# A change to a kernel

A Trainium2 kernel in raw Bass. Each change is traced through the code before it is run; then its result is given, and at the end why.

## The inputs

From the reference program:

~~~python
kernel_name = 'mk_conv_attn_hybrid_d2_conv_nchw512_r4_dbc99f'
~~~

The reference program's inputs, by name, type and shape:

~~~text
x: float32 [16, 128, 28, 28]
L0_conv_dw_w: float32 [128, 1, 3, 3]
L0_conv_dw_b: float32 [128]
L0_conv_bn1_g: float32 [128]
L0_conv_bn1_b: float32 [128]
L0_conv_bn1_m: float32 [128]
L0_conv_bn1_v: float32 [128]
L0_conv_pw_w: float32 [128, 128, 1, 1]
L0_conv_pw_b: float32 [128]
L0_conv_bn2_g: float32 [128]
L0_conv_bn2_b: float32 [128]
L0_conv_bn2_m: float32 [128]
L0_conv_bn2_v: float32 [128]
L1_attn_Wq: float32 [128, 128]
L1_attn_Wk: float32 [128, 128]
L1_attn_Wv: float32 [128, 128]
L1_ffn_Wr: float32 [128, 8]
L1_ffn_W1: float32 [8, 128, 512]
L1_ffn_b1: float32 [8, 512]
L1_ffn_W2: float32 [8, 512, 128]
L1_ffn_b2: float32 [8, 128]
~~~

## The kernel

This version passes the check below. Parts that the changes do not touch are left out, as marked.

~~~python
from contextlib import ExitStack
import concourse.bass as bass
from concourse import mybir
F32 = mybir.dt.float32
F16 = mybir.dt.float16
BF16 = mybir.dt.bfloat16
I32 = mybir.dt.int32
U32 = mybir.dt.uint32
ALU = mybir.AluOpType
ACT = mybir.ActivationFunctionType
AX = mybir.AxisListType
P = 128
IMAGES, SIDE = 16, 28
L = SIDE * SIDE
HALF = L // 2
TOKENS = IMAGES * L
TT, NT = 112, 7
PAD = SIDE + 2
TAPS = 9
PARTS, GROUP_CHANNELS = 4, 32
PLANE = PAD * PAD
EPS = 1e-5
BELOW_QK = 0.25 - 2.0 ** -26
GROUP = 4
DW_THRESH, PW_THRESH = 4.0, 0.001
V_THRESH = 0.3
E, HID = 8, 512
FC = HID // P
WSCALE = 64.0
TILE = 256
REGION = TOKENS + TILE
TILES = (2 * TOKENS + E * (TILE - 1)) // TILE
LEAST_TILES = 2 * TOKENS // TILE
XROWS = E * REGION + (TILES - LEAST_TILES + 1) * TILE
ROW = 2 * P + 6
FULL = L // P
REST = L - FULL * P
REST_AT = {10: (0, 8), 12: (8, 13), 15: (13, 16)}
SKIP = 1.0e6
MAXT = TOKENS // TILE + 1
BANK = 512
DEEP = 4
EARLY_IMAGES = 13
EARLY = -(-(2 * EARLY_IMAGES * L - E * (TILE - 1)) // TILE)
LATE = TILES - EARLY
HELD = IMAGES - 1
assert REST_AT[EARLY_IMAGES - 1][1] == EARLY_IMAGES and FULL == NT - 1
# ... lines 48 to 57 stand in the diff
TAKE = 16
STORE_DEEP = STORE_BATCHES * DEEP
HELD_AT = (0,)
LATE_TABLES_AT = 14
LATE_PARTS = 6
PADS_AT = 30
POOL_CONSTS, FIRST_CONSTS = 30, 5
W_LOADS = 16
GELU_HALF = FC // 2
WEIGHTS_AT = {1: (0, 1, 2, 3), 2: (4, 5), 3: (6, 7)}
FIRST_WEIGHTS = 4
HIGH_AT = {2: (0, 1, 2, 3), 3: (4, 5), 4: (6, 7)}
HIGH_OF = {n: k for k, ns in HIGH_AT.items() for n in ns}
LOADS_AT = {0: (0, 1, 2, 3), 1: (4, 5), 2: (6, 7)}
SPARE_AT = 4
CHANNEL_PARAMETERS = ("dw_b", "pw_b", "bn1_g", "bn1_b", "bn1_m", "bn1_v", "bn2_g", "bn2_b", "bn2_m", "bn2_v")
GN = 2 * NT
LOGITS = NT * P
NORMS = 2 * NT + 1
STEPS = IMAGES + 3
OVER_FIRST = (IMAGES * L - 2 * E * HID) // L
assert max(WEIGHTS_AT) < OVER_FIRST + 3 < 10
LOOP_FROM, LOOP_TO = 10, IMAGES - 2
SUM_PARTS = 7
DVE_STEPS = {"x": 4, "norm": 7, "z": 15}
def build(nc, a, out):
    xs16 = nc.dram_tensor("dispatched_rows", (XROWS, ROW), F16, kind="Internal").ap()
    xs = xs16.bitcast(U32)
    ys = nc.dram_tensor("expert_rows", (2 * TOKENS, P), F32, kind="Internal").ap()
    planes = nc.dram_tensor("conv_planes", (2, 2, P, PLANE), F16, kind="Internal").ap()
    x_img = a["x"].rearrange("b c h w -> b c (h w)")
    out_img = out.rearrange("b c h w -> b c (h w)")
    with ExitStack() as ctx:
# ... lines 91 to 99 left out
        before = sb("before", [P, P], BF16)
        table_warm = sb("table_warm", [P, 1], F32)
        ones = sb("ones", [P, P], BF16)
        causal = sb("causal", [P, TT], BF16)
# ... lines 104 to 119 left out
        xb_x1 = sb("xb_x1", [P, 4 * L], F32)
        xb = xb_x1[:, 0:2 * L].rearrange("p (u l) -> p u l", u=2)
        x1 = xb_x1[:, 2 * L:4 * L].rearrange("p (u l) -> p u l", u=2)
        pad_words = PLANE + PARTS * PLANE
        conv_y = sb("conv_y", [P, pad_words + 3 * L], F32)
# ... lines 125 to 128 left out
        xn64 = conv_y[:, pad_words:pad_words + L]
        h1 = conv_y[:, pad_words + L:pad_words + 2 * L]
        h2 = conv_y[:, pad_words + 2 * L:pad_words + 3 * L]
# ... lines 132 to 147 left out
        xn = part(NT * P)[0:TT, :].rearrange("p (t c) -> p t c", t=NT)
        xt = part(L)
        xf = part(NT * P).rearrange("p (t c) -> p t c", t=NT)
        sq = part(L // 2).bitcast(BF16)
        sk = part(L // 2).bitcast(BF16)
        sv = part(NT * P // 2)[0:TT, :].bitcast(BF16)
        seen_g = sb("seen_g", [P, NT * (L + TT)], BF16)
        seen = seen_g[0:TT, :]
        t2 = part(2 * L).rearrange("p (u l) -> p u l", u=2)
        t2_all = sb("t2_all", [P, IMAGES * L], F32)
        staged = t2_all[:, IMAGES * L - 2 * E * HID:IMAGES * L].rearrange("p (n e h) -> p n e h", n=2, e=E)
# ... lines 159 to 169 left out
        rests = sb("rests", [P, IMAGES * REST], F32)
# ... lines 171 to 175 left out
        over = tbig[:, 1, 0:E * MAXT].rearrange("p (e m) -> p e m", e=E)
        upto = sb("upto", [P, 2 * E, 2 * E], F32)
        region_step = sb("region_step", [P, 2 * E], F32)
        late = sb("late", [P, 5, 2 * E + 1], F32)
        early_base = sb("early_base", [P, E], F32)
        used = sb("used", [P, E + 1], F32)
        tcol = sb("tcol", [P, 4, TILES], F32)
        tile_no = sb("tile_no", [P, TILES], F32)
        tile_row = sb("tile_row", [P, TILES], I32)
        tile_expert = sb("tile_expert", [P, TILES], F32)
        tile_w = sb("tile_w", [P, TILES], I32)
        pad_at = sb("pad_at", [P, E], I32)
        pad_rows = sb("pad_rows", [P, 2, ROW], F16)
        fld = sb("fld", [P, 2, DEEP, 2, 3], F32)
        xrt = sb("xrt", [P, DEEP, 2, TILE], F16)
        ghl = xb_x1[:, 0:2 * FC * TILE].bitcast(F16).rearrange("p (u h k) -> p u h k", u=2, h=2)
        y = conv_y[:, 0:STORE_DEEP * 2 * P].rearrange("p (u s c) -> p u s c", u=STORE_DEEP, s=2)
        mine = sb("mine", [P, 2, DEEP, 2], F32)
        arg = sb("arg", [P, 2, DEEP, 2], F32)
        tanh = sb("tanh", [P, 2, DEEP, 2], F32)
        share = sb("share", [P, 2, DEEP, 2], F32)
        dest = sb("dest", [P, STORE_BATCHES, DEEP, 2], I32)
        w1_place = w1[:, :, :].rearrange("p n c -> p (n c)").bitcast(F32)
        w2_place = w2[:, :, :].rearrange("p n c -> p (n c)").bitcast(F32)
        fetched = p1_area[0:TT, :].rearrange("p (u t k d) -> p u t k d", u=FETCHED, t=NT, k=2)
        behind_y = conv_y[0:TT, STORE_DEEP * 2 * P:STORE_DEEP * 2 * P + 2 * NT * P].rearrange("p (t k d) -> p t k d", t=NT, k=2)
# ... lines 202 to 207 stand in the diff
            "x_loaded_0", "x_loaded_1", "again_0", "again_1", "gstat_ready", "gmean_ready", "gvar_ready", "xn_ready", "xhi_ready", "xlo_ready", "high_out", "plane_out", "stacked_0", "stacked_1", "tile_gate", "plane_gate", "conv_ready",
            "h1_ready", "pwm_ready", "pw_ready", "h2_ready", "x1_ready",
            "stats1_ready", "stats2_ready", "var_ready", "root_ready", "norm_ready",
            "t1_ready", "xn1_ready", "xnt_ready", "xt_ready",
            "q_ready", "k_ready", "v_ready", "sq_ready", "sk_ready", "sv_ready",
            "score_ready", "seen_ready", "tri_ready", "att_ready", "t2_ready", "t2_kept_0", "t2_kept_1",
            "t2t_ready", "logit_read", "xn2_ready", "hi_ready", "lo_ready", "chosen_ready", "rank_ready", "rank_read",
            "rows_ready", "sent_0", "sent_1", "gates", "staged_0", "staged_1", "staged_2", "staged_3", "w_mean", "w_centred", "b1_loaded_2", "b1_loaded_3", "b1_loaded_4", "w_hi_ready", "w_lo_ready",
            "numbers", "tokens_ready", "dve_w", "dve_x", "dve_norm", "dve_z", "dve_tab", "dve_b",
            "dve_early", "early_kept", "tables_early", "tables_late", "pad_ready", "padded",
# ... lines 218 to 224 stand in the diff
            if b < FETCHED:
                return fetched[:, b]
# ... lines 227 to 234 stand in the diff
        PAIRS = IMAGES // 2
        def some(value):
            return not (isinstance(value, int) and value <= 0)
        class Step:
            def __init__(self, k, j, u, held=False):
                self.k, self.j, self.u, self.held = k, j, u, held
            def image(self, d):
                if isinstance(self.k, int) and not 0 <= self.k - d < IMAGES:
                    return None
                if isinstance(self.k, int) and self.held != (d == 4 and self.k - d >= HELD):
                    return None
                return self.k - d, self.j + (self.u - d) // 2, (self.u - d) % 2
            def normed(self):
                return self.image(0) or self.image(2) or self.image(4)
        def held_step(i):
            return Step(i + 4, (i + 4) // 2, i % 2, held=True)
        def steps(eng, body, end=STEPS):
            for k in range(LOOP_FROM):
                body(Step(k, k // 2, k % 2))
            with eng.Fori(LOOP_FROM // 2, LOOP_TO // 2) as j:
                body(Step(2 * j, j, 0))
                body(Step(2 * j + 1, j, 1))
            for k in range(LOOP_TO, end):
                body(Step(k, k // 2, k % 2))
        def chunks(i):
# ... lines 260 to 270 left out
        def table(engine, entries, t, count, most):
            if isinstance(t, int):
                count = min(count, TILES - t)
# ... lines 274 to 278 left out
        def store_uses(b, tiles=TILES):
            return sum(1 for t in range(tiles) if t // DEEP % STORE_BATCHES == b)
# ... lines 281 to 283 left out
        def sum_pair(i):
            return pa if i < COMBINED else psum[(i - COMBINED) % SUM_DEEP]
# ... lines 286 to 290 left out
        def _(sp):
# ... lines 292 to 308 left out
            spare = TILES - LEAST_TILES + 1
# ... lines 310 to 317 left out
            def stack_high(i, j, u):
                if some(64 * j):
                    gate(f"stacked_{u}", 64 * j)
                if some(i - 1):
# ... lines 322 to 336 left out
            def body(step):
# ... lines 338 to 340 left out
                if step.image(3):
# ... lines 342 to 345 left out
                    sp.dma_start(t2_all[:, bass.ds(i * L, L)], t2[:, u, :]).then_inc(S[f"t2_kept_{u}"], 16)
                    sp.dma_start(rests[:, bass.ds(i * REST, REST)], t2[:, u, FULL * P:L]).then_inc(S[f"t2_kept_{u}"], 16)
                    if not isinstance(i, int) or i + 2 < IMAGES:
# ... lines 349 to 352 left out
                if step.image(0) and (not isinstance(step.k, int) or step.k + 2 < IMAGES):
# ... lines 354 to 357 left out
                    sp.wait_ge(S["w_mean"], n + 1)
                    sp.dma_start(staged[P - 1:P, 0, n, :], a["L1_ffn_b1"][n:n + 1]).then_inc(S[f"b1_loaded_{HIGH_OF[n]}"], 16)
                if isinstance(step.k, int):
                    for n in LOADS_AT.get(step.k, ()):
                        stage_weights(n)
                    if step.k == SPARE_AT:
                        pad_spare_tiles()
            steps(sp, body, STEPS - 1)
            sp.wait_ge(S["b2_split"], 2)
            sp.dma_start(b2[0:1, :], b2_tmp[:, 0, :]).then_inc(S["b2_moved"], 16)
            sp.dma_start(b2[1:2, :], b2_tmp[:, 1, :]).then_inc(S["b2_moved"], 16)
            tiles_at = {}
            def take_rows(t):
                count = min(DEEP, TILES - t)
                tiles_at.update(zip(range(t, t + count), table(mybir.EngineType.SP, tile_row, t, count, XROWS - TILE)))
            def load_tile(t):
                q, half = batch_of(t)
                slot = t % DEEP
                if some(2 * (t - DEEP + 1)):
                    sp.wait_ge(S["h_ready"], 2 * (t - DEEP + 1))
                sp.dma_start_transpose(xrt[:, slot, :, :], xs16[bass.ds(tiles_at[t], TILE), 0:2 * P]).then_inc(S[f"xrt_loaded_{slot}"], 16)
                if slot == 0 and some(q - 1):
                    sp.wait_ge(S["dest_ready"], q - 1)
                sp.dma_start(fld[:, half, slot, :, :], xs16[bass.ds(tiles_at[t], TILE), 2 * P:ROW].bitcast(F32).rearrange("(s p) c -> p s c", p=P)).then_inc(S[f"fields_{half}"], 16)
            def place_pad(e):
                if e == 0:
# ... lines 384 to 395 stand in the diff
            take_rows(0)
            for t in range(AHEAD):
                load_tile(t)
            body(Step(STEPS - 1, (STEPS - 1) // 2, (STEPS - 1) % 2))
            for t in range(AHEAD, TILES):
                if PADS_AT <= t < PADS_AT + E:
                    place_pad(t - PADS_AT)
                if t == EARLY:
                    sp.wait_ge(S["sent_0"], sent_before(IMAGES, None))
                    sp.wait_ge(S["sent_1"], sent_before(IMAGES + 1, None))
                    sp.wait_ge(S["padded"], 16 * (E + spare))
# ... lines 407 to 433 stand in the diff
            done = [0]
            def const(ins):
                done[0] += 1
                ins.then_inc(S["pool_const"], 1)
            def settle():
                pool.wait_ge(S["pool_const"], done[0])
            ga = group_avg[:].rearrange("p (g r) -> p g r", r=GROUP)
            const(G.memset(group_avg[:], 1.0 / GROUP))
            const(G.memset(st[:], 0.0))
            const(G.memset(var[:], 1.0))
            settle()
            const(G.affine_select(out=ga, in_=ga, compare_op=ALU.is_ge, fill=0.0, base=0, pattern=[[-GROUP, P // GROUP], [0, GROUP]], channel_multiplier=1))
            settle()
            const(G.affine_select(out=ga, in_=ga, compare_op=ALU.is_ge, fill=0.0, base=GROUP - 1, pattern=[[GROUP, P // GROUP], [0, GROUP]], channel_multiplier=-1))
            assert done[0] == FIRST_CONSTS, done
            const(G.memset(plane[:, :, :], 0.0))
            const(G.memset(ident[:], 0.0))
            const(G.memset(upto[:], 1.0))
            const(G.memset(region_step[:], float(REGION)))
            const(G.memset(ident16[:], 0.0))
            const(G.memset(before[:], 1.0))
            const(G.memset(causal[:], 1.0))
            const(G.memset(ones[:], 1.0))
            const(G.memset(avg_all[:], 1.0 / P))
            const(G.memset(two_rows[:], 1.0))
            const(G.memset(below_qk[:], -BELOW_QK))
# ... lines 460 to 468 left out
            const(G.affine_select(out=causal[:], in_=causal[:], compare_op=ALU.is_ge, fill=0.0, base=0, pattern=[[1, TT]], channel_multiplier=-1))
# ... lines 470 to 473 left out
            const(G.iota(tile_no[:], [[1, TILES]], base=0, channel_multiplier=0, allow_small_or_imprecise_dtypes=True))
# ... lines 475 to 488 left out
            number(G.affine_select(out=token[:, 0:FULL], in_=token[:, 0:FULL], compare_op=ALU.is_ge, fill=0.0, base=TT - 1, pattern=[[-REST, FULL]], channel_multiplier=-1))
            number(G.iota(wrapped[:], [[NT * REST + 1, FULL]], base=1 - L, channel_multiplier=NT, allow_small_or_imprecise_dtypes=True))
            number(G.affine_select(out=wrapped[:], in_=wrapped[:], compare_op=ALU.is_ge, fill=0.0, base=-TT, pattern=[[REST, FULL]], channel_multiplier=1))
            number(G.tensor_tensor(token[:, 0:FULL], token[:, 0:FULL], wrapped[:], ALU.add))
            number(G.iota(token[:, FULL:NT], [[0, 1]], base=NT * (TT - REST) + NT - 1, channel_multiplier=NT, allow_small_or_imprecise_dtypes=True))
            number(G.memset(rest_image[:], 0.0))
            for n in range(1, P // REST):
                number(G.affine_select(out=rest_image[:], in_=rest_image[:], compare_op=ALU.is_ge, fill=float(n * (L - NT * REST)), base=n * REST - 1, pattern=[[0, 1]], channel_multiplier=-1))
# ... lines 497 to 566 left out
            def store_tile(t):
                place, slot = t // DEEP % STORE_BATCHES, t % DEEP
                gate("y_copied", t + 1)
                for s in range(2):
                    if s == 1 and t + 3 < TILES:
                        gate("g_ready", 2 * (t + 3) + 2)
                    pool.indirect_dma_start(
                        ys, bass.IndirectOffsetOnAxis(ap=dest[:, place, slot, s:s + 1].bitcast(U32), axis=0),
                        y[:, t % STORE_DEEP, s, :], None, bounds_check=table_end, oob_is_err=False).then_inc(S[f"stored_{place}"], 16)
            for t in range(TILES):
                for i in range(HELD, IMAGES):
# ... lines 578 to 583 left out
            for i in POOL_SUMS:
                pool.wait_ge(S[f"yl_loaded_{ROW_BUFFER_OF[i]}"], loads_of(i))
                G.tensor_tensor(rows_of(i)[:, :, 0, :], rows_of(i)[:, :, 0, :], rows_of(i)[:, :, 1, :], ALU.add).then_inc(S["ysum_pool"], 1)
        @block.tensor
        def _(pe):
            T = nc.tensor
            pe.wait_ge(S["pool_const"], FIRST_CONSTS)
            def turn_weights():
                pe.wait_ge(S["pool_const"], POOL_CONSTS)
                pe.wait_ge(S["w_loaded"], 16 * W_LOADS)
                for n in range(4):
                    last = T.transpose(pa[:, n * P:(n + 1) * P], w_raw[:, n, :], ident[:])
                last.then_inc(S["w_turned"], 1)
# ... lines 597 to 599 left out
            def group_mean(i):
                if some(i - 2):
# ... lines 602 to 616 left out
            def conv(step, i, j, u, first, end):
# ... lines 618 to 622 left out
                for tap in range(first, end):
                    ky, kx = tap // 3, tap % 3
                    for h in range(2):
                        for g in range(PARTS):
                            last = T.matmul(pa[g * GROUP_CHANNELS:(g + 1) * GROUP_CHANNELS, h * BANK:h * BANK + HALF], tap_w[:, g, tap, :],
                                            stacked_rows[:, u, g, ky + 14 * h:ky + 14 * h + 14, kx:kx + SIDE],
                                            start=(tap == 0), stop=(tap == TAPS - 1), tile_position=(0, g * GROUP_CHANNELS))
                if end == TAPS:
                    last.then_inc(S["conv_ready"], 1)
            def pointwise(step, i):
# ... lines 633 to 638 left out
                for h in range(2):
                    last = T.matmul(pd[:, h * BANK:h * BANK + HALF], pw_masked[:], h1[:, h * HALF:(h + 1) * HALF], start=True, stop=True)
                last.then_inc(S["pw_ready"], 1)
            def turn_x1(step, i, u):
                if isinstance(i, int) and i == 0:
                    pe.wait_ge(S["w_centred"], FIRST_WEIGHTS)
                if some(i):
                    pe.wait_ge(S["sq_ready"], i)
                pe.wait_ge(S["x1_ready"], i + 1)
                for t in range(NT):
                    last = T.transpose(pb[0:TT, t * P:(t + 1) * P], x1[:, u, t * TT:(t + 1) * TT], ident[:])
                last.then_inc(S["t1_ready"], 1)
            def turn_xn(i):
                pe.wait_ge(S["xn1_ready"], i + 1)
                for t in range(NT):
                    last = T.transpose(pb[:, t * P:t * P + TT], xn[:, t, :], ident[0:TT, 0:TT])
                last.then_inc(S["xnt_ready"], 1)
            def project(pair, w, ready):
                for c0, c1 in ((0, BANK), (BANK, L)):
                    last = T.matmul(pair[:, c0:c1], w_t[:, w, :], xt[:, c0:c1], start=True, stop=True)
                last.then_inc(S[ready], 1)
# ... lines 660 to 668 left out
            def values(i):
                if some(i):
                    pe.wait_ge(S["t2_ready"], i)
                pe.wait_ge(S["xt_ready"], i + 1)
                for t in range(NT):
                    last = T.matmul(pc[0:TT, t * P:(t + 1) * P], xt[:, t * TT:(t + 1) * TT], w_t[:, 2, :], start=True, stop=True)
                last.then_inc(S["v_ready"], 1)
            def scores(step, i, ts):
                for t in ts:
                    width = L - t * TT
# ... lines 679 to 689 left out
                    for c0 in range(0, width, BANK):
                        c1 = min(c0 + BANK, width)
                        last = T.matmul(score_pair(t)[0:TT, c0:c1], sk[:, t * TT:(t + 1) * TT], sq[:, t * TT + c0:t * TT + c1], start=True, stop=True)
                    last.then_inc(S["score_ready"], 1)
            def attend(i):
                pe.wait_ge(S["tri_ready"], i + 1)
                pe.wait_ge(S["sv_ready"], i + 1)
                for h in range(2):
                    tiles = [t for t in range(NT) if t * TT < (h + 1) * HALF]
                    for t in tiles:
                        l0 = max(t * TT, h * HALF)
                        last = T.matmul(pc[:, h * BANK + l0 - h * HALF:h * BANK + HALF], sv[:, t * P:(t + 1) * P],
                                        seen[:, t * L + l0:t * L + (h + 1) * HALF], start=(t == 0), stop=(t == tiles[-1]))
                last.then_inc(S["att_ready"], 1)
            def turn_t2(i, u):
                if isinstance(i, int) and i >= IMAGES - 2:
                    pe.wait_ge(S["xn2_ready"], i)
                pe.wait_ge(S["h2_ready"], min(i + 3, IMAGES) if isinstance(i, int) else i + 3)
# ... lines 708 to 716 left out
            def logits(i, u, pair):
                for t in range(FULL):
                    last = T.matmul(pair[:, LOGITS + t * E:LOGITS + (t + 1) * E], t2[:, u, t * P:(t + 1) * P], wr_c[:], start=True, stop=True)
                if chunks(i) > FULL:
                    last = T.matmul(pair[0:height(i, FULL), LOGITS + FULL * E:LOGITS + NT * E], rest_of(i), wr_c[:], start=True, stop=True)
                last.then_inc(S["t2t_ready"], 1)
            def rank(i, pair):
# ... lines 724 to 726 left out
                for t in range(count):
                    last = T.matmul(pair[:, 0:(t + 1) * E].rearrange("p (t e) -> p t e", e=E), ones[:, :],
                                    chosen[:, (t + 1) * E:(t + 2) * E].rearrange("p (k e) -> p k e", k=1).broadcast_to([P, t + 1, E]),
                                    start=False, stop=(t == count - 1))
                last.then_inc(S["rank_ready"], 1)
# ... lines 732 to 777 left out
            def held_t2(i):
                pe.wait_ge(S["h2_ready"], IMAGES)
# ... lines 780 to 791 left out
            def hidden(t):
# ... lines 793 to 795 left out
                for f in range(FC):
                    if f % GELU_HALF == 0 and some(2 * (t - 2) + 1):
                        pe.wait_ge(S["ghl_ready"], 2 * (t - 2) + f // GELU_HALF + 1)
                    for m, (wp, xp) in enumerate(((0, 0), (0, 1), (1, 0))):
                        last = T.matmul(hp[:, f * TILE:(f + 1) * TILE], w1[:, wp, bass.ds(w0 + f * P, P)],
                                        xrt[:, slot, xp, :], start=(m == 0), stop=(m == 2))
                    if f % GELU_HALF == GELU_HALF - 1:
                        last.then_inc(S["h_ready"], 1)
            def output(t):
                w0, c0 = experts[t] * HID, experts[t] * P
                if some(t - 1):
                    pe.wait_ge(S["y_copied"], t - 1)
                pe.wait_ge(S["ghl_ready"], 2 * t + 2)
                for s in range(2):
# ... lines 810 to 812 left out
                    for f in range(FC):
                        for m, (wp, gp) in enumerate(((0, 0), (1, 0), (0, 1))):
                            last = T.matmul(dst, ghl[:, t % 2, gp, f * TILE + s * P:f * TILE + (s + 1) * P],
                                            w2[:, wp, bass.ds(w0 + f * P, P)], start=False, stop=(f == FC - 1 and m == 2))
                last.then_inc(S["y_ready"], 1)
# ... lines 818 to 822 left out
            def turn_sum(i):
                if i <= COMBINED:
                    if some(i):
                        pe.wait_ge(S["o_ready"], i)
                elif i < COMBINED + SUM_DEEP:
                    if i == COMBINED + SUM_DEEP - 1:
                        pe.wait_ge(S["y_copied"], TILES)
                else:
                    pe.wait_ge(S["o_ready"], i + 1 - SUM_DEEP)
                if i in POOL_SUMS:
                    pe.wait_ge(S["ysum_pool"], sums_before(i, POOL_SUMS))
                else:
                    pe.wait_ge(S["ysum_ready"], sums_before(i, VECTOR_SUMS))
                for t in range(NT):
                    last = T.transpose(sum_pair(i)[:, t * P:t * P + TT], rows_of(i)[:, t, 0, :], ident[0:TT, 0:TT])
                last.then_inc(S["yt_ready"], 1)
            take_experts(0, TAKE)
            hidden(0)
            pe.wait_ge(S["t2_ready"], IMAGES)
            hidden(1)
            for t in range(TILES):
                for i in range(HELD, IMAGES):
# ... lines 845 to 849 left out
                if t + 2 < TILES:
                    hidden(t + 2)
                if (t + 3) % TAKE == 0 and t + 3 < TILES:
                    take_experts(t + 3, min(TAKE, TILES - t - 3))
                output(t)
                for i in range(COMBINED):
                    if t == COMBINE_AT + COMBINE_EVERY * i + 2:
                        turn_sum(i)
            for i in range(COMBINED, IMAGES):
                turn_sum(i)
        @block.scalar
        def _(act):
            A = nc.scalar
# ... lines 863 to 872 left out
            def normalise(i, u):
                if some(i):
                    act.wait_ge(S["xlo_ready"], i)
                A.activation(xn64[:, :], xb[:, u, :], ACT.Identity, scale=gs[:, 22:23], bias=shift[:, GN:GN + 1]).then_inc(S["xn_ready"], 1)
            def high_plane(i):
                if some(16 * i):
# ... lines 879 to 884 left out
            def first_relu(i):
                if isinstance(i, int) and i == 0:
                    act.wait_ge(S["consts_ready"], 1)
                if some(i):
# ... lines 889 to 892 left out
            def second_relu(i):
                if some(i):
# ... lines 895 to 898 left out
            def norm_first(ts):
                for t in ts:
                    last = A.activation(xn[:, t, :], pb[0:TT, t * P:(t + 1) * P], ACT.Identity,
                                        scale=rstd[0:TT, t:t + 1], bias=shift[0:TT, t:t + 1])
                last.then_inc(S["xn1_ready"], 1)
            def norm_second(i, pair, ts):
                for t in ts:
                    m = height(i, t)
                    last = A.activation(xf[0:m, t, 0:P - 1], pair[0:m, t * P:t * P + P - 1], ACT.Identity,
                                        scale=rstd[0:m, NT + t:NT + t + 1], bias=shift[0:m, NT + t:NT + t + 1])
                if chunks(i) - 1 in ts:
                    last.then_inc(S["xn2_ready"], 1)
            def copy_xt(i):
                if some(i):
                    act.wait_ge(S["v_ready"], i)
                act.wait_ge(S["xnt_ready"], i + 1)
                A.activation(xt[:, :].rearrange("p (t k) -> p t k", k=TT), pb[:, 0:NT * P].rearrange("p (t k) -> p t k", k=P)[:, :, 0:TT],
                             ACT.Copy).then_inc(S["xt_ready"], 1)
            def see(i, ts):
                for t in ts:
                    if t == 0:
                        if some(i):
                            act.wait_ge(S["att_ready"], i)
                    act.wait_ge(S["score_ready"], i * NT + t + 1)
                    A.activation(seen[:, t * L + t * TT:(t + 1) * L], score_pair(t)[0:TT, 0:L - t * TT], ACT.Sign).then_inc(S["seen_ready"], 1)
            def over_threshold(out_, pair, i, ready, done):
                act.wait_ge(S[ready], i + 1)
                A.activation(out_, pair[:, 0:L], ACT.Relu, bias=below_qk[:, 0:1]).then_inc(S[done], 1)
            def high_rows(i, j, u):
                if some(sent_before(i, j)):
# ... lines 929 to 939 left out
            def body(step):
# ... lines 941 to 949 left out
                if add:
                    if some(add[0]):
# ... lines 952 to 962 left out
                if moe:
                    if some(moe[0]):
# ... lines 965 to 980 left out
            def high_half(t):
                if some(t - 1):
                    act.wait_ge(S["y_ready"], t - 1)
                for h in range(2):
                    act.wait_ge(S["g_ready"], 2 * t + h + 1)
                    A.activation(ghl[:, t % 2, 0, h * 2 * TILE:(h + 1) * 2 * TILE], hidden_half(t, h), ACT.Copy).then_inc(S["g_hi_ready"], 1)
            def gate_tanh(q, half):
                act.wait_ge(S["arg_ready"], q + 1)
                A.activation(tanh[:, half, :, :], arg[:, half, :, :], ACT.Tanh).then_inc(S["tanh_ready"], 1)
            gelu(0)
            high_half(0)
            gate_tanh(0, 0)
            gelu(1)
            high_half(1)
            for t in range(TILES):
                for i in range(HELD, IMAGES):
                    at = HELD_AT[i - HELD]
                    if t == at + 2:
                        deviations(held_step(i))
                    if t == at + 4:
                        act.wait_ge(S["norm_ready"], i + 5)
                        act.wait_ge(S["lo_ready"], i)
                    if at + 4 <= t < at + 8:
                        norm_second(i, pa, range(2 * (t - at - 4), min(2 * (t - at - 3), chunks(i))))
                    if t == at + 8:
                        high_rows(i, i // 2, i % 2)
                if t + 2 < TILES:
                    gelu(t + 2)
                    high_half(t + 2)
# ... lines 1010 to 1020 stand in the diff
            class Chain:
                def __init__(self, name, base):
                    self.name, self.base, self.n = name, base, 0
                def __call__(self, ins, part=None, image=None):
                    ins.then_inc(S[self.name], 1)
                    self.n += 1
                    if part is not None:
                        group_sums(part, image)
                    dve.wait_ge(S[self.name], self.base + self.n)
            def bc_last(ap, n):
                return ap.rearrange("p (t k) -> p t k", k=1).broadcast_to([ap.shape[0], ap.shape[1], n])
            def bc_mid(ap, n):
                return ap.rearrange("p (k e) -> p k e", k=1).broadcast_to([ap.shape[0], n, ap.shape[1]])
            def newton(link, v, r, t0, t1, out_):
                link(V.reciprocal(out_, r))
                link(V.scalar_tensor_tensor(out=t0, in0=out_, scalar=-0.5, in1=out_, op0=ALU.mult, op1=ALU.mult))
                link(V.tensor_tensor(t1, t0, v, ALU.mult))
                link(V.scalar_tensor_tensor(out=out_, in0=t1, scalar=1.5, in1=out_, op0=ALU.add, op1=ALU.mult))
            chan_bn = chan[:, 2:10].rearrange("p (l k) -> p l k", l=2)
            def block_variances():
                dve.wait_ge(S["w_loaded"], 16 * W_LOADS)
                V.tensor_scalar(bn[:, :, 0], chan_bn[:, :, 3], EPS, None, ALU.add).then_inc(S["bn_var"], 1)
            def block_scales():
                link = Chain("dve_set", 0)
                dve.wait_ge(S["bn_root"], 1)
# ... lines 1046 to 1066 left out
            def group_sums(part, image):
# ... lines 1068 to 1074 left out
                elif part == 1:
                    V.bn_stats(gst[:, 6:12], xb[:, u, HALF:L]).then_inc(S["dve_w"], 1)
# ... lines 1077 to 1086 left out
                elif part == 6:
                    dve.wait_ge(S["dve_w"], 3 * i + 3)
                    V.scalar_tensor_tensor(out=gs[:, 9:10], in0=gs[:, 4:5], scalar=float(L // 4), in1=gs[:, 5:6],
                                           op0=ALU.mult, op1=ALU.add).then_inc(S["gstat_ready"], 1)
            def group_variance(i):
                dve.wait_ge(S["gmean_ready"], i + 1)
                V.tensor_scalar(gs[:, 14:15], pc[:, 0:1], 0.25, None, ALU.mult)
                V.tensor_scalar(gs[:, 15:16], pc[:, 1:2], 1.0 / L, EPS, ALU.mult, ALU.add)
# ... lines 1095 to 1097 left out
            def first_stats(pair):
                for t in range(NT):
                    last = V.bn_stats(st[0:TT, 6 * t:6 * t + 6], pair[0:TT, t * P:(t + 1) * P])
                last.then_inc(S["stats1_ready"], 1)
            def second_stats(i, pair):
                for t in range(chunks(i)):
                    m = height(i, t)
                    last = V.bn_stats(st[0:m, 6 * (NT + t):6 * (NT + t) + 6], pair[0:m, t * P:(t + 1) * P])
                last.then_inc(S["stats2_ready"], 1)
# ... lines 1107 to 1118 left out
            def scales(link, step, pair):
# ... lines 1120 to 1135 left out
                V.scalar_tensor_tensor(out=shift[0:TT, 0:NT], in0=ln[0:TT, 0, 0:NT], scalar=-0.5, in1=rstd[0:TT, 0:NT],
                                       op0=ALU.mult, op1=ALU.mult).then_inc(S["norm_ready"], 1)
            def mask_weights(i):
                link = Chain("dve_x", DVE_STEPS["x"] * i)
                dve.wait_ge(S["h1_ready"], i + 1)
                if some(i):
# ... lines 1142 to 1154 left out
            def spikes(out_, in_, i, threshold, ready, done):
                dve.wait_ge(S[ready], i + 1)
                V.tensor_scalar(out_, in_, threshold, None, ALU.is_ge).then_inc(S[done], 1)
            def hide_later(i):
                if some(NT * i + NT):
                    dve.wait_ge(S["seen_ready"], NT * i + NT)
                diag = seen.rearrange("p (t k) -> p t k", k=L + TT)[:, :, 0:TT]
                V.tensor_tensor(diag, diag, bc_mid(causal[0:TT, :], NT), ALU.mult).then_inc(S["tri_ready"], 1)
            def add_attention(i, j, u):
                if some(32 * j):
# ... lines 1165 to 1183 left out
            def route(i, j, u, following, att):
# ... lines 1185 to 1201 left out
                if some(sent_before(i, j)):
# ... lines 1203 to 1207 left out
                link(V.tensor_scalar(token[:, 0:count], token[:, 0:count], float(L), None, ALU.add))
                if count > FULL:
                    V.tensor_scalar(token[:, FULL:NT], token[:, FULL:NT], float(L * (REST_AT[i][1] - REST_AT[i][0] - 1)), None, ALU.add)
# ... lines 1211 to 1234 left out
            def body(step):
                norm, cnv, add, att, moe = (step.image(d) for d in range(5))
                following = step.image(-1) if not isinstance(step.k, int) or step.k + 1 < IMAGES else None
# ... lines 1238 to 1277 left out
                if add:
                    spikes(sv[:, :], pc[0:TT, 0:NT * P], add[0], V_THRESH, "v_ready", "sv_ready")
# ... lines 1280 to 1300 left out
            def tile_experts(link, ends, t0, count, runs):
                ended = tbig[:, 0, 0:count * runs].rearrange("p (t e) -> p t e", e=runs)
                link(V.tensor_tensor(ended, bc_last(tile_no[:, 0:count], runs), bc_mid(ends, count), ALU.is_ge))
                V.tensor_reduce(tile_expert[:, t0:t0 + count], ended, AX.X, ALU.add)
            def tile_rows(link, skips, t0, count, first, runs):
# ... lines 1306 to 1310 left out
                V.tensor_scalar(tile_row[:, t0:t0 + count], tcol[:, 1, 0:count], first, None, ALU.add)
# ... lines 1312 to 1328 left out
            def late_tables(part):
# ... lines 1330 to 1348 left out
                elif part == 5:
                    link(V.tensor_scalar(tcol[:, 2, 0:LATE], tile_expert[:, EARLY:TILES], float(E), -float(E), ALU.is_ge, ALU.mult))
                    link(V.tensor_tensor(tile_expert[:, EARLY:TILES], tile_expert[:, EARLY:TILES], tcol[:, 2, 0:LATE], ALU.add))
                    V.tensor_scalar(tile_w[:, EARLY:TILES], tile_expert[:, EARLY:TILES], float(E - 1), None, ALU.min)
# ... lines 1353 to 1363 left out
            def fields(q, half):
                f = fld[:, half, :, :, :]
                first = q * DEEP
                place, uses = q % STORE_BATCHES, q // STORE_BATCHES
                if some(uses):
                    dve.wait_ge(S[f"stored_{place}"], 32 * DEEP * uses)
                count = min(DEEP, TILES - q * DEEP)
                dve.wait_ge(S[f"fields_{half}"], 8 * DEEP * (q - half) + 16 * count)
                f = f[:, 0:count]
                link = Chain("dve_b", q)
                link(V.tensor_tensor(mine[:, half, 0:count, :], f[:, :, :, 1], bc_last(tile_expert[:, first:first + count], 2), ALU.is_equal))
                V.scalar_tensor_tensor(out=arg[:, half, 0:count, :], in0=mine[:, half, 0:count, :], scalar=0.5, in1=f[:, :, :, 2],
                                       op0=ALU.subtract, op1=ALU.mult).then_inc(S["arg_ready"], 1)
                V.tensor_tensor(dest[:, place, 0:count, :], mine[:, half, 0:count, :], f[:, :, :, 0], ALU.add).then_inc(S["dest_ready"], 1)
            def split(t):
                for h in range(2):
                    dve.wait_ge(S["g_hi_ready"], 2 * t + h + 1)
                    V.tensor_tensor(ghl[:, t % 2, 1, h * 2 * TILE:(h + 1) * 2 * TILE], hidden_half(t, h),
                                    ghl[:, t % 2, 0, h * 2 * TILE:(h + 1) * 2 * TILE], ALU.subtract).then_inc(S["ghl_ready"], 1)
            def gate(q, half):
                dve.wait_ge(S["tanh_ready"], q + 1)
                V.tensor_scalar(share[:, half, :, :], tanh[:, half, :, :], 0.5 / WSCALE, 0.5 / WSCALE, ALU.mult, ALU.add).then_inc(S["gate_ready"], 1)
            def gated(t):
                slot, (q, half) = t % DEEP, batch_of(t)
                dve.wait_ge(S["y_ready"], t + 1)
                if slot == 0:
                    dve.wait_ge(S["gate_ready"], q + 1)
                b0 = (t % 2) * BANK
                V.tensor_tensor(y[:, t % STORE_DEEP, :, :], pd[:, b0:b0 + 2 * P].rearrange("p (s c) -> p s c", s=2),
                                bc_last(share[:, half, slot, :], P), ALU.mult).then_inc(S["y_copied"], 1)
            def sum_rows(i):
                dve.wait_ge(S[f"yl_loaded_{ROW_BUFFER_OF[i]}"], loads_of(i))
                V.tensor_tensor(rows_of(i)[:, :, 0, :], rows_of(i)[:, :, 0, :], rows_of(i)[:, :, 1, :], ALU.add).then_inc(S["ysum_ready"], 1)
# ... lines 1397 to 1405 stand in the diff
            def combine_early(t):
                if t == COMBINE_AT:
                    dve.wait_ge(S["t2_kept_0"], 32 * PAIRS)
                    dve.wait_ge(S["t2_kept_1"], 32 * PAIRS)
                for i in range(COMBINED):
                    at = COMBINE_AT + COMBINE_EVERY * i
                    if t == at:
                        sum_rows(i)
                    if t == at + 2:
                        add_rows(i, 0, SUM_HALF)
                    if t == at + 4:
                        add_rows(i, SUM_HALF, NT)
            fields(0, 0)
            split(0)
            gate(0, 0)
            split(1)
            for t in range(TILES):
                for i in range(HELD, IMAGES):
                    at, step = HELD_AT[i - HELD], held_step(i)
                    norm_link = Chain("dve_norm", DVE_STEPS["norm"] * (i + 4))
                    if t == at + 1:
                        dve.wait_ge(S["t2t_ready"], i + 1)
                        second_stats(i, pa)
                        take_logits(i, pa)
                        variances(norm_link, step)
                    if t == at + 3:
                        norm_link.n = DVE_STEPS["norm"] - 4
                        scales(norm_link, step, pa)
                    if t == at + 4:
                        z_link = route(i, i // 2, i % 2, None, None)
                    if t == at + 9:
                        place(z_link, i, i % 2, pa)
                        low_rows(i, i % 2)
                if LATE_TABLES_AT <= t < LATE_TABLES_AT + LATE_PARTS:
                    late_tables(t - LATE_TABLES_AT)
                gated(t)
                if t % DEEP == 2 and t + 2 < TILES:
                    q, half = batch_of(t + 2)
                    fields(q, half)
                if t + 2 < TILES:
                    split(t + 2)
                if t % DEEP == DEEP - 1 and t + 1 < TILES:
                    q, half = batch_of(t + 1)
                    gate(q, half)
                combine_early(t)
            combine_early(TILES)
            for i in range(COMBINED, COMBINED + SUM_AHEAD):
                sum_rows(i)
            for i in range(COMBINED, IMAGES):
                if i + SUM_AHEAD in VECTOR_SUMS:
                    sum_rows(i + SUM_AHEAD)
                add_rows(i, 0, NT)
_INS = ["x"] + ["L0_conv_" + n for n in ("dw_w", "dw_b", "bn1_g", "bn1_b", "bn1_m", "bn1_v", "pw_w", "pw_b", "bn2_g", "bn2_b", "bn2_m", "bn2_v")] \
    + ["L1_attn_" + n for n in ("Wq", "Wk", "Wv")] + ["L1_ffn_" + n for n in ("Wr", "W1", "b1", "W2", "b2")]
def kernel(**inputs):
    import numpy as _np
    import concourse.bacc as _bacc
    from concourse import mybir as _mybir
    from concourse.bass_utils import run_bass_kernel_spmd as _run
    nc = _bacc.Bacc("TRN2", target_bir_lowering=False, num_devices=1)
    arrays, args = {}, {}
    for name in _INS:
        v = _np.ascontiguousarray(inputs[name])
        arrays[f"in_{name}"] = v
        args[name] = nc.dram_tensor(f"in_{name}", v.shape, _mybir.dt.from_np(v.dtype), kind="ExternalInput").ap()
    shape = tuple(inputs["x"].shape)
    out = nc.dram_tensor("out_0", shape, _mybir.dt.float32, kind="ExternalOutput").ap()
    build(nc, args, out)
    r = _run(nc, [arrays], core_ids=[0])
    return r.results[0]["out_0"]
~~~

## The check

Each version is built for the chip and then run in the instruction-level simulator with its race detector on. The run must end, and the outputs must be finite and agree with the reference within bounds. A version can fail by a data race, a semaphore race, a deadlock, NaN or inf, wrong values, a read of memory that it has not written, or a refusal by the build. The simulator fills memory that was never written with NaN and refuses most reads of bytes that still belong to an earlier tile.

## Change 1, to the kernel above

~~~diff
--- before.py
+++ after.py
@@ -48,10 +48,11 @@
 AHEAD = 4
 KNOWN = -(-((2 * EARLY_IMAGES * L + E * (TILE - 1)) // TILE + 1) // DEEP) * DEEP
 FETCHED = 6
-ROW_BUFFER_OF = (0, 1, 2, 3, 4, 5, 6, 0, 1, 2, 3, 7, 8, 9, 10, 4)
+ROW_BUFFER_OF = (0, 1, 2, 3, 4, 5, 6, 0, 1, 2, 7, 8, 3, 9, 10, 4)
 SUM_DEEP, SUM_AHEAD, SUM_HALF = 4, 2, 4
-COMBINED, COMBINE_AT, COMBINE_EVERY = 4, 92, 3
-FETCH_AT, FETCHED_AMONG = 96, 7
+OUT_BUFFER_OF = (0, 1, 2, 3, 4, 5, 6, 7, 0, 1, 2, 3, 4, 5, 6, 7)
+COMBINED, COMBINE_AT, COMBINE_EVERY = 4, 93, 3
+FETCH_AT, FETCHED_AMONG = 91, 7
 POOL_SUMS = (7, 8, 9, 11, 12, 13)
 VECTOR_SUMS = tuple(i for i in range(IMAGES) if i not in POOL_SUMS)
 STORE_BATCHES = 4
@@ -202,6 +203,7 @@
         over_w1 = w1_place[0:TT, 0:4 * NT * P].rearrange("p (u t k d) -> p u t k d", u=2, t=NT, k=2)
         over_w2 = w2_place[0:TT, 0:4 * NT * P].rearrange("p (u t k d) -> p u t k d", u=2, t=NT, k=2)
         o = seen_g[:, 0:2 * SUM_DEEP * L].bitcast(F32).rearrange("p (u l) -> p u l", u=SUM_DEEP)
+        o_late = xb_x1[:, 0:SUM_DEEP * L].rearrange("p (u l) -> p u l", u=SUM_DEEP)
         S = {n: sem(n) for n in (
             "w_loaded", "dw_loaded", "pool_const", "w_turned", "w_copied", "consts_ready", "bn_var", "bn_root",
             "dve_taps", "taps_ready", "dve_set", "b2_split", "b2_moved",
@@ -218,7 +220,7 @@
             "xrt_loaded_0", "xrt_loaded_1", "xrt_loaded_2", "xrt_loaded_3", "fields_0", "fields_1",
             "h_ready", "g_ready", "g_hi_ready", "ghl_ready", "arg_ready", "tanh_ready", "gate_ready",
             "dest_ready", "y_ready", "y_copied", "stored_0", "stored_1", "stored_2", "stored_3",
-            "yl_loaded_0", "yl_loaded_1", "yl_loaded_2", "yl_loaded_3", "yl_loaded_4", "yl_loaded_5", "yl_loaded_6", "yl_loaded_7", "yl_loaded_8", "yl_loaded_9", "yl_loaded_10", "ysum_ready", "ysum_pool", "yt_ready", "o_ready", "out_0", "out_1", "out_2", "out_3",
+            "yl_loaded_0", "yl_loaded_1", "yl_loaded_2", "yl_loaded_3", "yl_loaded_4", "yl_loaded_5", "yl_loaded_6", "yl_loaded_7", "yl_loaded_8", "yl_loaded_9", "yl_loaded_10", "ysum_ready", "ysum_pool", "yt_ready", "o_ready", "out_0", "out_1", "out_2", "out_3", "out_4", "out_5", "out_6", "out_7",
         )}
         def rows_of(i):
             b = ROW_BUFFER_OF[i]
@@ -227,8 +229,16 @@
             if b == FETCHED:
                 return behind_y
             return over_w1[:, b - 7] if b < 9 else over_w2[:, b - 9]
+        y_img = ys.rearrange("(b p r) d -> b p (r d)", b=IMAGES, p=TT)
+        def load_y(eng, i):
+            eng.dma_start(rows_of(i).rearrange("p t k d -> p (t k d)"), y_img[i]).then_inc(S[f"yl_loaded_{ROW_BUFFER_OF[i]}"], 16)
         def loads_of(i):
             return 16 * ROW_BUFFER_OF[:i + 1].count(ROW_BUFFER_OF[i])
+        def out_of(i):
+            b = OUT_BUFFER_OF[i]
+            return o[:, b, :] if b < SUM_DEEP else o_late[:, b - SUM_DEEP, :]
+        def outs_before(i):
+            return 16 * OUT_BUFFER_OF[:i].count(OUT_BUFFER_OF[i])
         def sums_before(i, owned):
             return sum(1 for n in owned if n <= i)
         block = ctx.enter_context(nc.Block())
@@ -384,12 +394,9 @@
                     sp.wait_ge(S["tables_late"], 1)
                 place = table(mybir.EngineType.SP, pad_at, e, 1, XROWS - TILE)[0]
                 sp.dma_start(xs[bass.ds(place, TILE), :].rearrange("(s p) c -> p s c", p=P), pad_rows[:, :, :].bitcast(U32)).then_inc(S["padded"], 16)
-            y_img = ys.rearrange("(b p r) d -> b p (r d)", b=IMAGES, p=TT)
-            def load_y(i):
-                sp.dma_start(rows_of(i).rearrange("p t k d -> p (t k d)"), y_img[i]).then_inc(S[f"yl_loaded_{ROW_BUFFER_OF[i]}"], 16)
             def store_out(i):
                 sp.wait_ge(S["o_ready"], i + 1)
-                sp.dma_start(out_img[i], o[:, i % SUM_DEEP, :]).then_inc(S[f"out_{i % SUM_DEEP}"], 16)
+                sp.dma_start(out_img[i], out_of(i)).then_inc(S[f"out_{OUT_BUFFER_OF[i]}"], 16)
             sp.wait_ge(S["tables_early"], 1)
             for u in range(2):
                 sp.wait_ge(S[f"sent_{u}"], sent_before(EARLY_IMAGES + (EARLY_IMAGES - u) % 2, None))
@@ -407,27 +414,28 @@
                 if t % DEEP == 0:
                     take_rows(t)
                 load_tile(t)
-                if t == FETCH_AT:
-                    for b in range(STORE_BATCHES):
-                        sp.wait_ge(S[f"stored_{b}"], 32 * store_uses(b, KNOWN))
-                if FETCH_AT <= t < FETCH_AT + FETCHED_AMONG:
-                    load_y(t - FETCH_AT)
-            for i in range(COMBINED):
+            for b in range(STORE_BATCHES):
+                sp.wait_ge(S[f"stored_{b}"], 32 * store_uses(b, KNOWN))
+            for i in range(2):
                 sp.wait_ge(S["yt_ready"], i + 1)
-                load_y(FETCHED_AMONG + i)
-                if i < COMBINED - 1:
-                    store_out(i)
+                load_y(sp, 7 + i)
+                store_out(i)
+            sp.wait_ge(S["yt_ready"], 3)
+            load_y(sp, 9)
             sp.wait_ge(S["h_ready"], 2 * TILES)
-            for i in (11, 12):
-                load_y(i)
-            store_out(COMBINED - 1)
+            load_y(sp, 10)
+            load_y(sp, 11)
+            store_out(2)
+            sp.wait_ge(S["yt_ready"], 4)
+            load_y(sp, 12)
+            store_out(3)
             for b in range(STORE_BATCHES):
                 sp.wait_ge(S[f"stored_{b}"], 32 * store_uses(b))
             sp.wait_ge(S["y_ready"], TILES)
             for i in (13, 14):
-                load_y(i)
+                load_y(sp, i)
             sp.wait_ge(S["yt_ready"], 5)
-            load_y(15)
+            load_y(sp, 15)
         @block.gpsimd
         def _(pool):
             G = nc.gpsimd
@@ -1010,11 +1018,16 @@
                 if t % DEEP == 2 and t + 2 < TILES:
                     q, half = batch_of(t + 2)
                     gate_tanh(q, half)
+                if t == FETCH_AT:
+                    for b in range(STORE_BATCHES):
+                        act.wait_ge(S[f"stored_{b}"], 32 * store_uses(b, KNOWN))
+                if FETCH_AT <= t < FETCH_AT + FETCHED_AMONG:
+                    load_y(act, t - FETCH_AT)
             for i in range(COMBINED, IMAGES):
                 act.wait_ge(S["o_ready"], i + 1)
-                act.dma_start(out_img[i], o[:, i % SUM_DEEP, :]).then_inc(S[f"out_{i % SUM_DEEP}"], 16)
-            for u in range(SUM_DEEP):
-                act.wait_ge(S[f"out_{u}"], 16 * IMAGES // SUM_DEEP)
+                act.dma_start(out_img[i], out_of(i)).then_inc(S[f"out_{OUT_BUFFER_OF[i]}"], 16)
+            for u in range(2 * SUM_DEEP):
+                act.wait_ge(S[f"out_{u}"], 16 * OUT_BUFFER_OF.count(u))
         @block.vector
         def _(dve):
             V = nc.vector
@@ -1397,9 +1410,9 @@
             def add_rows(i, t0, t1):
                 if t0 == 0:
                     dve.wait_ge(S["yt_ready"], i + 1)
-                    if some(16 * (i // SUM_DEEP)):
-                        dve.wait_ge(S[f"out_{i % SUM_DEEP}"], 16 * (i // SUM_DEEP))
-                last = V.tensor_tensor(o[:, i % SUM_DEEP, :].rearrange("p (q t) -> p t q", t=NT)[:, t0:t1], sum_pair(i)[:, 0:NT * P].rearrange("p (t k) -> p t k", k=P)[:, t0:t1, 0:TT],
+                    if some(outs_before(i)):
+                        dve.wait_ge(S[f"out_{OUT_BUFFER_OF[i]}"], outs_before(i))
+                last = V.tensor_tensor(out_of(i).rearrange("p (q t) -> p t q", t=NT)[:, t0:t1], sum_pair(i)[:, 0:NT * P].rearrange("p (t k) -> p t k", k=P)[:, t0:t1, 0:TT],
                                        t2_all[:, i * L:(i + 1) * L].rearrange("p (t k) -> p t k", k=TT)[:, t0:t1], ALU.add)
                 if t1 == NT:
                     last.then_inc(S["o_ready"], 1)
~~~

### Trace

1. Hunks in order.
   - Constants: `ROW_BUFFER_OF` moves images 10, 11, 12 to buffers 7, 8, 3. `OUT_BUFFER_OF` is new, with eight out buffers. `COMBINE_AT` goes from 92 to 93, and `FETCH_AT` from 96 to 91.
   - `o_late` is a view of `xb_x1` words 0 to 4L.
   - Semaphores `out_4` to `out_7` are new.
   - `y_img` and `load_y(eng, i)` are hoisted; `out_of` and `outs_before` are new.
   - SP: `store_out` uses `out_of`; the early fetch leaves the tile loop; the tail is reordered.
   - ACT: the early fetch of images 0 to 6 is issued at t = 91 to 97; the final stores and waits cover eight semaphores.
   - DVE: `add_rows` writes `out_of(i)` and waits on `outs_before`.

2. Sizes. TOKENS = 16 × 784 = 12544. TILES = (25088 + 8 × 255) // 256 = 27128 // 256 = 105, since 105 × 256 = 26880 and 106 × 256 = 27136. Tile loops therefore run t = 0 to 104. KNOWN: (20384 + 2040) // 256 = 87, plus 1 is 88, a multiple of 4, so KNOWN = 88.

3. Row buffers. Buffers 0 to 6 first hold images 0 to 6. Image 7 reuses buffer 0 after `yt_ready` 1, image 8 buffer 1 after 2, image 9 buffer 2 after 3, image 12 buffer 3 after 4, and image 15 buffer 4 after 5. Each wait means that the PE transposes of the previous occupant have completed. `loads_of` gives 16 for a first load and 32 for a second, under the same semaphore name as the load. The count matches.

4. Do buffers 7 and 8 overwrite live `w1`? `load_y(sp, 10)` and `load_y(sp, 11)` follow `sp.wait_ge(S["h_ready"], 2 * TILES)`, that is 210, after the last `hidden`. Buffers 9 and 10 lie over `w2` and are loaded after `y_ready` 105. Both stay behind the last weight read.

5. ACT fetch at t = 91. Group g of four tiles uses batch g % 4; 88 tiles are 22 groups, giving 6, 6, 5, 5 uses and thresholds 768, 768, 640, 640. Could tiles from 88 on meet these counts early? Group 22 uses batch 2, and `fields(22)` first waits for `stored_2` ≥ 32 × 4 × 5 = 640 before it writes `dest`, so its stores come later; group 23 does the same on batch 3. Batches 0 and 1 follow at groups 24 and 25 with 768. The counts are unambiguous.

6. Can that ACT wait stall the pipeline? Pool's store of tile 87 needs `y_copied` 88 and, at s = 1, `g_ready` 2 × 90 + 2 = 182, which is `gelu(90)`. ACT has issued `gelu(93)` by that point. DVE's `gated(87)` needs `y_ready` 88 and an old tanh batch. No cycle arises. The contents of `p1_area` are in left-out lines; the seven fetches also lie late in the tile phase.

7. `o_late` against `ghl`. `ghl` covers words 0 to 2 × 4 × 256 = 2048 of `xb_x1`, and `o_late` covers all 3136, so they overlap. The first `o_late` write would be `add_rows(4, 0, NT)` behind `yt_ready` 5. On PE, `turn_sum(4)` stands after the whole tile loop, including `output(104)`. The Trainium skill, on TensorE, states that matmuls start and complete in program order, so `yt_ready` 5 would imply that all reads of `ghl` are done. The ACT and DVE writers of `ghl` precede those reads through `ghl_ready`. The overlap is ordered.

8. Out buffers. Image 8 reuses buffer 0 with `outs_before(8)` = 16, the store of image 0, issued by SP. ACT stores image 8 only after `o_ready` 9, hence after that wait. The final target is 32 on each of eight semaphores, two stores each. The arithmetic agrees.

9. `COMBINE_AT` = 93 with `COMBINE_EVERY` = 3 and `COMBINED` = 4. In `combine_early`, `at = COMBINE_AT + COMBINE_EVERY * i`:
   - i = 0: sum at 93, first half at 95, second half at 97.
   - i = 1: 96, 98, 100.
   - i = 2: 99, 101, 103.
   - i = 3: 102, 104, 106.
   
   The DVE calls are `combine_early(t)` for t = 0 to 104, then `combine_early(TILES)` with t = 105. Does any call supply t = 106 for `if t == at + 4: add_rows(i, SUM_HALF, NT)`? The printed tail passes from `combine_early(TILES)` directly to `sum_rows(i)` for i = 4 and 5. With the old value 92 the last second half fell at 101 + 4 = 105, which that extra call served. With 93 it falls at 106 and is never emitted.

10. Consequence. `o_ready` is incremented only `if t1 == NT`. For image 3 only `add_rows(3, 0, 4)` is issued, so no increment comes. After images 0, 1 and 2, `o_ready` stands at 3. PE emits `turn_sum(3)` at t = 93 + 9 + 2 = 104, still in the loop; it needs `o_ready` 3, supplied by DVE at t = 103. `yt_ready` reaches 4.

11. Next, PE enters `for i in range(COMBINED, IMAGES): turn_sum(i)` with i = 4. The branch `i <= COMBINED` executes `pe.wait_ge(S["o_ready"], i)`, that is ≥ 4, with the value at 3. DVE, after `sum_rows(4)` and `sum_rows(5)`, reaches `add_rows(4, 0, NT)`, which waits for `yt_ready` ≥ 5, supplied only by that blocked `turn_sum(4)`. Could another increment of `o_ready` break this? The next one comes from `add_rows(4, 0, NT)` itself, which is blocked. The cycle is closed.

12. Other engines. SP waits in `store_out(3)` for `o_ready` 4. ACT waits at `o_ready` ≥ 5 for image 4. Pool can complete the sums of images 7, 8, 9, 11 and 12, but image 13's load stands behind SP's blocked `store_out(3)`. Nothing outside frees the cycle.

13. Weighing. The missing second half of image 3 would also leave part of an output buffer unwritten, but its store waits for `o_ready` 4 and never issues, so no bad bytes are read first. Steps 3 to 8 leave no earlier fault. The stall does not depend on the schedule: PE waits for `o_ready` 4 and DVE for `yt_ready` 5. The forecast is a deadlock at the end of the tile loop.

Verdict before the run: it deadlocks (chance of passing: 3 in 100).

### Result

The version deadlocked.

~~~text
DeadlockException: Deadlock detected!
simulate(): machine quiescent with 11 timeline(s) still parked — deadlock:
  Core 0: DVE waits for PE, PE waits for DVE.
  The program has branches, so an instruction said to be still to come may never run.
  Core 0: DVE is stuck at I-23251 (TensorTensor, kernel.py:1415): yt_ready (Sem227) is 4 and must be >= 5. PE I-18156 (Matmult, kernel.py:845) would add 1, but comes 7 instructions after I-18149, where PE is stuck; 11 more instructions would add to it.
  Core 0: PE is stuck at I-18149 (EventSemaphore, just before kernel.py:845): o_ready (Sem228) is 3 and must be >= 4. DVE I-23251 (TensorTensor, kernel.py:1415) would add 1, but DVE is stuck at it; 11 more instructions would add to it.
  Core 0: SP is stuck at I-2220 (DMACopy, kernel.py:399): o_ready (Sem228) is 3 and must be >= 4. DVE I-23251 (TensorTensor, kernel.py:1415) would add 1, but DVE is stuck at it; 11 more instructions would add to it.
  Core 0: ACT is stuck at I-20136 (DMACopy, kernel.py:1028): o_ready (Sem228) is 3 and must be 
~~~

## Trying a fix

Step 9 already found it. `COMBINE_AT` = 93 puts image 3's second half at t = 106, past `combine_early(TILES)`. DVE's printed wait is `yt_ready` 4 against 5, PE's and SP's `o_ready` 3 against 4; ACT's line is cut. One more call supplies the missing increment and keeps 93.

~~~diff
--- before.py
+++ after.py
@@ -1463,4 +1463,5 @@
                 combine_early(t)
             combine_early(TILES)
+            combine_early(TILES + 1)
             for i in range(COMBINED, COMBINED + SUM_AHEAD):
                 sum_rows(i)
~~~

The call with t = 106 matches only `at + 4` for i = 3, so it emits one second half and brings `o_ready` to 4 before `sum_rows(4)`. PE and SP then go on. What the stall hid now runs: `o_late` over `ghl`, the reuse of out buffers, the loads of images 13 to 15 and the final waits. Their printed counts and orders agree; left-out users of these areas are the remaining risk. Chance of passing: 88 in 100.

The patched version passed the check.

The run confirms that the call with t = 106 frees the stall, and that image 3's second half and the code behind it pass in the simulator; the patched version was not run on a chip. The patch cures the fault, adds no wait, and gives up no part of the change. `TILES + 1` is tied to the present constants. `COMBINE_AT` = 92 would also bring the last part within reach, at t = 105, at the price of that line.

## Why change 1 failed

The deciding rule comes from the code: a wait needs an increment that some emitted instruction makes. Before the change, 92 + 9 + 4 = 105 was served by the tail call `combine_early(TILES)`, with no call to spare. The skill pages list an unsatisfiable set of semaphore waits as a cause of kernel hangs, so a chip would hang as well (not run).

The trace in hindsight. The forecast was right. Step 9 decided it, with steps 10 and 11 closing the cycle. In step 12, "ACT waits at `o_ready` ≥ 5 for image 4" fits the code, and the message is cut before ACT's threshold, so that number rests on the code alone. Step 6 left the contents of `p1_area` to left-out lines; the failing run does not settle that doubt, though the patched version, which keeps the fetch at 91, met no fault there in the simulator. Step 13's unwritten half of image 3's buffer is the same missing call, and the patched version writes it.

To carry over. When a constant that schedules staged work inside an unrolled loop moves, recompute the trip of the last stage of the last item and check that the loop and its tail calls reach it.
